# A change to a kernel

A Trainium2 kernel in Tile for eight cores. Each change is traced through the code before it is run; then its result is given, and at the end why.

## The reference

~~~python
import numpy as np
import jax
import jax.numpy as jnp
def _softmax(x, axis=-1):
    return jax.nn.softmax(x, axis=axis)
def _gelu(x):
    return jax.nn.gelu(x, approximate=True)
def _silu(x):
    return jax.nn.silu(x)
def _sigmoid(x):
    return jax.nn.sigmoid(x)
def _layernorm(x, axis=-1, eps=1e-05):
    m = jnp.mean(x, axis=axis, keepdims=True)
    v = jnp.var(x, axis=axis, keepdims=True)
    return (x - m) / jnp.sqrt(v + eps)
def _scatter_add(tgt, idx, src, axis=0):
    return tgt.at[idx].add(src)
def _segment_sum(src, seg, n):
    return jax.ops.segment_sum(src, seg, n)
kernel_name = 'mk_prb_d1_jaxref_r4_0c5936'
def setup_float32(seed: int=0):
    np.random.seed(seed)
    _w = jnp.asarray
    def _L0_attn_setup():
        import jax, jax.numpy as jnp
        import numpy as np
        HIDDEN = 512
        KEY = 512
        EPS = 1e-05
        key = jax.random.key(0)
        k1, k2, k3 = jax.random.split(key, 3)
        B, S = (4, 512)
        x = jax.random.normal(k1, (B, S, HIDDEN), dtype=jnp.float32)
        bq = 1.0 / np.sqrt(HIDDEN)
        qkv = jax.random.uniform(k2, (HIDDEN, KEY * 3), minval=-bq, maxval=bq, dtype=jnp.float32)
        bo = 1.0 / np.sqrt(KEY)
        o_proj = jax.random.uniform(k3, (KEY, HIDDEN), minval=-bo, maxval=bo, dtype=jnp.float32)
        gamma = jnp.ones((HIDDEN,), dtype=jnp.float32)
        beta = jnp.zeros((HIDDEN,), dtype=jnp.float32)
        return {'x': x, 'qkv': qkv, 'o_proj': o_proj, 'gamma': gamma, 'beta': beta}
    _L0_attn_in = _L0_attn_setup()
    def _L0_ffn_setup():
        import jax, jax.numpy as jnp
        import numpy as np
        def _sparsify_2to4(h):
            B, S, I = h.shape
            g = h.reshape(B, S, I // 4, 4)
            a = jnp.abs(g)
            _, idx = jax.lax.top_k(a, 2)
            pos = jnp.arange(4)
            mask = (pos == idx[..., 0:1]) | (pos == idx[..., 1:2])
            return (g * mask.astype(g.dtype)).reshape(B, S, I)
        key = jax.random.key(0)
        k1, k2, k3, k4 = jax.random.split(key, 4)
        B, S, H, I = (4, 512, 512, 2048)
        x = jax.random.normal(k1, (B, S, H), dtype=jnp.float32)
        w_gate = jax.random.normal(k2, (H, I), dtype=jnp.float32) / np.sqrt(H)
        w_up = jax.random.normal(k3, (H, I), dtype=jnp.float32) / np.sqrt(H)
        w_down = jax.random.normal(k4, (I, H), dtype=jnp.float32) / np.sqrt(I)
        return {'x': x, 'w_gate': w_gate, 'w_up': w_up, 'w_down': w_down}
    _L0_ffn_in = _L0_ffn_setup()
    _d = {'L0_attn_x': _L0_attn_in['x'], 'L0_attn_qkv': _L0_attn_in['qkv'], 'L0_attn_o_proj': _L0_attn_in['o_proj'], 'L0_attn_gamma': _L0_attn_in['gamma'], 'L0_attn_beta': _L0_attn_in['beta'], 'L0_ffn_w_gate': _L0_ffn_in['w_gate'], 'L0_ffn_w_up': _L0_ffn_in['w_up'], 'L0_ffn_w_down': _L0_ffn_in['w_down']}
    _x0 = _d['L0_attn_x']
    _d['L0_attn_x'] = jax.random.normal(jax.random.fold_in(jax.random.key(0), 1), (1, 2048, 512), dtype=_x0.dtype)
    del _x0
    return _d
def reference_float32(L0_attn_x, L0_attn_qkv, L0_attn_o_proj, L0_attn_gamma, L0_attn_beta, L0_ffn_w_gate, L0_ffn_w_up, L0_ffn_w_down):
    def _L0_attn_ref(x, qkv, o_proj, gamma, beta):
        import jax, jax.numpy as jnp
        import numpy as np
        HIDDEN = 512
        KEY = 512
        EPS = 1e-05
        residual = x
        mu = jnp.mean(x, axis=-1, keepdims=True)
        var = jnp.mean((x - mu) ** 2, axis=-1, keepdims=True)
        x_norm = (x - mu) / jnp.sqrt(var + EPS) * gamma + beta
        q = x_norm @ qkv[:, :KEY]
        k = x_norm @ qkv[:, KEY:2 * KEY]
        v = x_norm @ qkv[:, 2 * KEY:]
        scale = 1.0 / jnp.sqrt(jnp.float32(KEY))
        scores = jnp.einsum('bsk,btk->bst', q, k) * scale
        S_len = x.shape[1]
        causal = jnp.tril(jnp.ones((S_len, S_len), dtype=bool))
        scores = jnp.where(causal[None], scores, -jnp.inf)
        attn = jax.nn.softmax(scores, axis=-1)
        out = attn @ v
        out = out @ o_proj
        return out + residual
    def _L0_ffn_ref(x, w_gate, w_up, w_down):
        import jax, jax.numpy as jnp
        import numpy as np
        def _sparsify_2to4(h):
            B, S, I = h.shape
            g = h.reshape(B, S, I // 4, 4)
            a = jnp.abs(g)
            _, idx = jax.lax.top_k(a, 2)
            pos = jnp.arange(4)
            mask = (pos == idx[..., 0:1]) | (pos == idx[..., 1:2])
            return (g * mask.astype(g.dtype)).reshape(B, S, I)
        h = jax.nn.silu(jnp.einsum('bsh,hi->bsi', x, w_gate)) * jnp.einsum('bsh,hi->bsi', x, w_up)
        h_sparse = _sparsify_2to4(h)
        return jnp.einsum('bsi,ih->bsh', h_sparse, w_down)
    x = L0_attn_x
    xn = _layernorm(x, axis=-1)
    x = x + _L0_attn_ref(xn, L0_attn_qkv, L0_attn_o_proj, L0_attn_gamma, L0_attn_beta) + _L0_ffn_ref(xn, L0_ffn_w_gate, L0_ffn_w_up, L0_ffn_w_down)
    return x
_drawn_inputs = setup_float32
def setup_float32(seed=0):
    import zlib
    import numpy as np
    out = dict(_drawn_inputs(seed))
    spreads = {'L0_attn_gamma': (1.0, 0.6), 'L0_attn_beta': (0.0, 0.526)}
    factors = {'L0_attn_qkv': 3.124, 'L0_attn_o_proj': 2.993}
    for name, (base, spread) in spreads.items():
        noise = np.random.default_rng([zlib.crc32(name.encode()), seed]).standard_normal(out[name].shape)
        drawn = base * np.exp(spread * noise) if base else spread * noise
        out[name] = jnp.asarray(drawn.astype(out[name].dtype))
    for name, factor in factors.items():
        out[name] = (out[name] * factor).astype(out[name].dtype)
    return out
def setup_inputs():
    return {k: jnp.asarray(v).astype(jnp.bfloat16) for k, v in setup_float32(0).items()}
def reference(**inputs):
    out = reference_float32(**{k: v.astype(jnp.float32) for k, v in inputs.items()})
    return jax.tree.map(lambda v: v.astype(jnp.bfloat16), out)
~~~

## The kernel

This version passes the check below.

~~~python
from concourse import mybir
import concourse.bass as bass
from concourse.libnrt import PhysicalAddress
from concourse.replica_groups import get_dma_mask_from_physical, logical_to_physical_core_id
F32 = mybir.dt.float32
BF16 = mybir.dt.bfloat16
I32 = mybir.dt.int32
ALU = mybir.AluOpType
ACTF = mybir.ActivationFunctionType
ENG = mybir.EngineType
AX = mybir.AxisListType
C = 8
R = 256
H = 512
KC = H // 128
NB = 16
ENGINES = 8
EPS = 1e-5
NEG = -1e30
SCALE = 1.0 / (512.0 ** 0.5)
BANKS = [[0], [1], [2], [3, 5], [4, 6, 7]]
PIECES = [[(0, 256), (256, 512)], [(0, 256), (256, 384), (384, 512)]]
def input_shard_spec():
    return {}
def kernel(tc, ins, outs):
    nc = tc.nc
    x = ins["L0_attn_x"].rearrange("a (r c) h -> (a c) r h", c=C)
    qkv, wo = ins["L0_attn_qkv"], ins["L0_attn_o_proj"]
    gam, bet = ins["L0_attn_gamma"], ins["L0_attn_beta"]
    w_gate, w_up, w_down = ins["L0_ffn_w_gate"], ins["L0_ffn_w_up"], ins["L0_ffn_w_down"]
    out = outs[0].rearrange("a (t r c) h -> (a t) r c h", t=2, c=C)
    with (
        tc.sbuf_pool(name="once", bufs=1) as P,
        tc.sbuf_pool(name="work", bufs=2) as W,
        tc.psum_pool(name="ps", bufs=5) as PS,
        tc.psum_pool(name="pf", bufs=3) as PF,
    ):
        walls = [P.tile([128, C, 256], BF16, name=n) for n in ("wall_a", "wall_v")]
        zT_all = [
            P.tile([128, C, 16, KC, 8], BF16, name="zT_all0"),
            P.tile([128, C, KC, 128], BF16, name="zT_all1"),
        ]
        z_all = [P.tile([128, 8, H], BF16, name=f"z_all{t}") for t in range(2)]
        o_tiles = [[P.tile([128, C, 256], BF16, name=f"o_all{t}{n}") for n in range(2)] for t in range(2)]
        rows = P.tile([128, 2, H], BF16, name="rows")
        gb = P.tile([2 * KC, 128], BF16, name="gb")
        wg = [P.tile([128, KC, 512], BF16, name=f"wg{g}") for g in range(4)]
        wu = [P.tile([128, KC, 512], BF16, name=f"wu{g}") for g in range(4)]
        wd = [P.tile([128, 4, H], BF16, name=f"wd{g}") for g in range(4)]
        def load_w(eng, tiles, w, g, k0=0, k1=KC):
            return eng.dma_start(
                out=tiles[g][:, k0:k1, :],
                in_=w[k0 * 128:k1 * 128, g * 512:(g + 1) * 512].rearrange("(k p) i -> p k i", p=128),
            )
        load_w(nc.scalar, wg, w_gate, 0, 0, 2)
        pid = nc.sync.partition_id()
        xt = P.tile([128, 2, H], BF16, name="xt")
        for t in range(2):
            nc.sync.dma_start(
                out=xt[:, t, :],
                in_=x[bass.ds(pid, 1), t * 128:(t + 1) * 128, :].rearrange("c r h -> (c r) h"),
            )
        hb = nc.sync.snap(pid // 2)
        half = nc.sync.snap(pid % 2)
        wqv = P.tile([128, 2, 512], BF16, name="wqv")
        wk = P.tile([128, 2, 512], BF16, name="wk")
        wos = P.tile([128, KC, 256], BF16, name="wos")
        nc.sync.dma_start(out=wqv[:, 0, :], in_=qkv[bass.ds(hb * 128, 128), 0:512])
        for a in range(2):
            nc.sync.dma_start(out=wk[:, a, :], in_=qkv[bass.ds(half * 256 + a * 128, 128), 512:1024])
        def load_gu(g):
            return load_w(nc.sync, wg, w_gate, g), load_w(nc.sync, wu, w_up, g)
        def load_d(g):
            return nc.sync.dma_start(out=wd[g][:], in_=w_down[g * 512:(g + 1) * 512, :].rearrange("(p e) h -> p e h", e=4))
        def hold(inst, producer, why):
            tc.add_manual_dep(
                inst.ins, producer.ins.name,
                mybir.DependencyInfo(mybir.DependencyClass.Sync, mybir.DependencyReason.DATA), reason=why,
            )
        groups = [list(range(C))]
        with (
            tc.collective(
                replica_groups=groups,
                shared_outs=[v[:] for v in walls + zT_all + z_all] + [v[:] for w in o_tiles for v in w],
                sems=7 + len(PIECES[0]) + len(PIECES[1]),
            ) as cc,
            tc.manual_schedule(engines={ENG.PE, ENG.SP, ENG.Pool, ENG.DVE, ENG.Activation}),
        ):
            nc.sync.dma_start(out=wqv[:, 1, :], in_=qkv[bass.ds(hb * 128, 128), 1024:1536])
            for i, v in enumerate((gam, bet)):
                nc.sync.dma_start(out=gb[4 * i:4 * i + 4, :], in_=v.rearrange("(k p) -> k p", k=KC))
            load_w(nc.sync, wg, w_gate, 0, 2, 4)
            load_w(nc.sync, wu, w_up, 0)
            for i, v in enumerate((gam, bet)):
                nc.sync.dma_start(out=rows[:, i, :], in_=v.rearrange("(a h) -> a h", a=1).broadcast_to([128, H]))
            nc.sync.dma_start(
                out=wos[:],
                in_=wo[:, bass.ds(half * 256, 256)].rearrange("(k p) o -> p k o", p=128),
            )
            load_w(nc.sync, wg, w_gate, 1)
            load_w(nc.sync, wu, w_up, 1)
            V, G = nc.vector, nc.gpsimd
            sent, o_sems = cc.sems[6], iter(cc.sems[7:])
            iw = P.tile([128, 128], F32, name="iw")
            ip = P.tile([128, 1], I32, name="ip")
            nc.gpsimd.iota(iw[:], pattern=[[1, 128]], base=0, channel_multiplier=0, allow_small_or_imprecise_dtypes=True)
            nc.gpsimd.iota(ip[:], pattern=[[0, 1]], base=0, channel_multiplier=1)
            ipa = P.tile([128, 1], I32, name="ipa")
            ipb = P.tile([128, 1], I32, name="ipb")
            ipf = P.tile([128, 1], F32, name="ipf")
            key = P.tile([128, 1], F32, name="key")
            keyb = P.tile([128, 1], F32, name="keyb")
            onesq = P.tile([128, 128], BF16, name="onesq")
            V.memset(onesq[:], 1.0)
            ramp = P.tile([128, 512], BF16, name="ramp")
            V.memset(ramp[:], 0.0)
            epsb = P.tile([128, 2], F32, name="epsb")
            V.memset(epsb[:, 0:1], EPS)
            V.memset(epsb[:, 1:2], EPS * EPS)
            ident = P.tile([128, 128], BF16, name="ident")
            V.tensor_copy(out=ipf[:], in_=ip[:])
            V.tensor_scalar(out=ident[:], in0=iw[:], scalar1=ipf[:], scalar2=None, op0=ALU.is_equal)
            V.tensor_scalar(out=ipa[:], in0=ip[:], scalar1=15, scalar2=3, op0=ALU.bitwise_and, op1=ALU.logical_shift_left)
            V.tensor_scalar(out=ipb[:], in0=ip[:], scalar1=4, scalar2=None, op0=ALU.logical_shift_right)
            V.tensor_copy(out=key[:], in_=ipa[:])
            V.tensor_copy(out=keyb[:], in_=ipb[:])
            V.tensor_tensor(out=key[:], in0=key[:], in1=keyb[:], op=ALU.add)
            mask8 = P.tile([128, 16, 8], BF16, name="mask8")
            V.tensor_scalar(
                out=mask8[:].rearrange("p t c -> p (t c)"), in0=iw[:], scalar1=key[:], scalar2=NEG, op0=ALU.is_lt, op1=ALU.mult
            )
            pidg = nc.gpsimd.partition_id()
            mask = P.tile([128, 2, 32], BF16, name="mask")
            nc.gpsimd.memset(mask[:, 0, 16:32], 0.0)
            nc.gpsimd.memset(mask[:, 1, 0:16], NEG)
            for j in range(2):
                nc.gpsimd.tensor_copy(
                    out=mask[:, j, 16 * j:16 * j + 16], in_=mask8[:, :, bass.ds(pidg, 1)].rearrange("p t c -> p (t c)")
                )
            stats = P.tile([128, 3, 6], F32, name="stats")
            mv = P.tile([128, 2, 2], F32, name="mv")
            sd = P.tile([128, 2], F32, name="sd")
            rs = P.tile([128, 4, 2], F32, name="rs")
            ratio = P.tile([128, 2], BF16, name="ratio")
            nmr = P.tile([128, 2], F32, name="nmr")
            y = P.tile([128, 2, H], BF16, name="y")
            xn = P.tile([128, 2, H], BF16, name="xn")
            resid = P.tile([128, 2, H], F32, name="resid")
            mean, var = mv[:, :, 0], mv[:, :, 1]
            def rstd(t, i, j):
                V.bn_aggr(out=mv[:, t, :], in_=stats[:, i:j, :])
                nc.scalar.activation(out=sd[:, t:t + 1], in_=var[:, t:t + 1], func=ACTF.Sqrt, bias=epsb[:, 0:1])
            def normalise(t):
                V.reciprocal(out=rs[:, 0, t:t + 1], in_=sd[:, t:t + 1])
                V.tensor_scalar(
                    out=xn[:, t, :], in0=xt[:, t, :], scalar1=mean[:, t:t + 1], scalar2=rs[:, 0, t:t + 1],
                    op0=ALU.subtract, op1=ALU.mult,
                )
            V.bn_stats(out=stats[:, 0, :], in_=xt[:, 0, :])
            rstd(0, 0, 1)
            V.bn_stats(out=stats[:, 1, :], in_=xt[:, 1, 0:256])
            normalise(0)
            V.bn_stats(out=stats[:, 2, :], in_=xt[:, 1, 256:512])
            def transpose4(src, evac, pool=PF, tag="pf"):
                ps = pool.tile([128, KC, 128], BF16, name=tag, tag=tag)
                for k in range(KC):
                    nc.tensor.transpose(ps[:, k, :], src(k), ident[:])
                evac(ps)
            wT = P.tile([128, 4, KC, 128], BF16, name="wT")
            def wt(i, src, evac):
                transpose4(lambda k: src[:, k * 128:(k + 1) * 128], lambda ps: evac(out=wT[:, i, :, :], in_=ps[:]), PS, "sc")
            idle = PS.tile([128, 512], F32, name="sc", tag="sc")
            for _ in range(9):
                nc.tensor.matmul(idle[:], onesq[:], ramp[:], start=True, stop=True)
            xnT = P.tile([128, KC, R], BF16, name="xnT")
            zT = [P.tile([128, 16, KC, 8], BF16, name="zT0"), P.tile([128, KC, 128], BF16, name="zT1")]
            zT_rows = [zT[0][:].rearrange("p r k b -> p k b r"), zT[1][:]]
            xqT = P.tile([128, KC, R], BF16, name="xqT")
            def rows_T(t):
                transpose4(
                    lambda k: xn[:, t, k * 128:(k + 1) * 128],
                    lambda ps: V.tensor_copy(out=xnT[:, :, t * 128:(t + 1) * 128], in_=ps[:]),
                )
            wt(0, wqv[:, 0, :], nc.scalar.copy)
            rstd(1, 1, 3)
            wt(1, wk[:, 0, :], nc.scalar.copy)
            rows_T(0)
            wt(2, wk[:, 1, :], nc.scalar.copy)
            normalise(1)
            wt(3, wqv[:, 1, :], V.tensor_copy)
            psg = PS.tile([128, 2 * KC], BF16, name="sc", tag="sc")
            nc.tensor.transpose(psg[:], gb[:], ident[0:2 * KC, 0:2 * KC])
            nc.scalar.activation(out=rs[:, 2, :], in_=var, func=ACTF.Sqrt, bias=epsb[:, 1:2], scale=1.0 + EPS)
            warm = P.tile([128, 1], F32, name="warm")
            nc.scalar.activation(out=warm[:], in_=epsb[:, 0:1], func=ACTF.Silu)
            pa = PS.tile([128, 256], F32, name="sc", tag="sc")
            def query_slice():
                for a in range(2):
                    for k in range(KC):
                        nc.tensor.matmul(pa[:, a * 128:(a + 1) * 128], wT[:, 0, k, :], wT[:, 1 + a, k, :], start=k == 0, stop=k == KC - 1)
            hidden = {0: (P.tile([128, 4, R], BF16, name="h0"), W.tile([128, 4, R], BF16, name="a", tag="a"))}
            gates0 = [PF.tile([128, 2, R], F32, name="pf", tag="pf") for _ in range(2)]
            def gate0(k0, e2, r):
                for e in range(2):
                    for k in (k0, k0 + 1):
                        nc.tensor.matmul(
                            gates0[e2][:, e, r], wg[0][:, k, 2 * e2 + e::4], xnT[:, k, r],
                            start=(k, r.start, e) == (0, 0, 0), stop=k == KC - 1, skip_group_check=True,
                        )
            for k0, e2 in ((0, 0), (0, 1), (2, 0)):
                gate0(k0, e2, slice(0, 128))
            rows_T(1)
            gate0(2, 1, slice(0, 128))
            query_slice()
            for e2 in range(2):
                for k0 in (0, 2):
                    gate0(k0, e2, slice(128, R))
            V.reciprocal(out=rs[:, 2, :], in_=rs[:, 2, :])
            V.tensor_tensor(out=ratio[:], in0=sd[:], in1=rs[:, 2, :], op=ALU.mult)
            ratios = P.tile([128, 2, 128], BF16, name="ratios")
            V.tensor_copy(out=ratios[:], in_=ratio[:, :, None].broadcast_to([128, 2, 128]))
            gbc = P.tile([128, 2 * KC], F32, name="gbc")
            V.tensor_copy(out=gbc[:], in_=psg[:])
            gsc = P.tile([128, KC], F32, name="gsc")
            V.tensor_scalar(out=gsc[:], in0=gbc[:, 0:KC], scalar1=SCALE, scalar2=None, op0=ALU.mult)
            psr = PS.tile([128, R], F32, name="sc", tag="sc")
            for t in range(2):
                nc.tensor.matmul(psr[:, t * 128:(t + 1) * 128], ratios[:, t, :], ident[:], start=True, stop=True)
            ratioT = P.tile([128, R], BF16, name="ratioT")
            V.tensor_copy(out=ratioT[:], in_=psr[:])
            for t in range(2):
                src, by = xnT[:, :, t * 128:(t + 1) * 128], ratioT[:, None, t * 128:(t + 1) * 128].broadcast_to([128, KC, 128])
                if t == 0:
                    src, by = (v.rearrange("p k (b r) -> p k b r", r=16) for v in (src, by))
                V.tensor_tensor(out=zT_rows[t], in0=src, in1=by, op=ALU.mult)
            V.tensor_scalar(out=rs[:, 3, :], in0=rs[:, 0, :], scalar1=1.0, scalar2=None, op0=ALU.add)
            V.scalar_tensor_tensor(out=nmr[:], in0=mean, scalar=-1.0, in1=rs[:, 0, :], op0=ALU.mult, op1=ALU.mult)
            def second_norm(t):
                yf = W.tile([128, H], F32, name="yf", tag="yf")
                V.scalar_tensor_tensor(
                    out=yf[:], in0=xt[:, t, :], scalar=mean[:, t:t + 1], in1=rows[:, 0, :], op0=ALU.subtract, op1=ALU.mult
                )
                V.scalar_tensor_tensor(
                    out=y[:, t, :], in0=yf[:], scalar=rs[:, 2, t:t + 1], in1=rows[:, 1, :], op0=ALU.mult, op1=ALU.add
                )
            wmine = P.tile([128, 2, 256], BF16, name="wmine")
            def value_slice():
                ps = PS.tile([128, 256], F32, name="sc", tag="sc")
                for k in range(KC):
                    nc.tensor.matmul(ps[:], wT[:, 3, k, :], wos[:, k, :], start=k == 0, stop=k == KC - 1)
                nc.scalar.copy(out=wmine[:, 1, :], in_=ps[:])
            def exchange_weights(i):
                inc = cc.remote_dma_broadcast_einops(walls[i][:], wmine[:, i, :], remote_sem=cc.sems[i], repeat="R p f -> S p R f")
                cc.wait_inc(cc.sems[i], inc, acquire=[walls[i][:]])
            def exchange_keys(t):
                inc = cc.remote_dma_broadcast_einops(
                    zT_all[t][:].rearrange("p c r k b -> p c (r k b)" if t == 0 else "p c k r -> p c (k r)"),
                    zT[t][:].rearrange("p r k b -> p (r k b)" if t == 0 else "p k r -> p (k r)"),
                    remote_sem=cc.sems[2 + t], repeat="R p f -> S p R f",
                )
                cc.wait_inc(cc.sems[2 + t], inc, acquire=[zT_all[t][:]])
            def queries(t):
                for k in range(KC):
                    q = xqT[:, k, t * 128:(t + 1) * 128]
                    G.tensor_scalar(
                        out=q.rearrange("p (b r) -> p b r", r=16) if t == 0 else q, in0=zT_rows[t][:, k],
                        scalar1=gbc[:, k:k + 1], scalar2=gbc[:, KC + k:KC + k + 1], op0=ALU.mult, op1=ALU.add,
                    )
            hs = [P.tile([128, 4, R], BF16, name=f"hs{g}") for g in range(4)]
            marks, counts = {}, {}
            def gate(g, e2):
                if e2 == 0:
                    hidden[g] = (P.tile([128, 4, R], BF16, name=f"h{g}"), W.tile([128, 4, R], BF16, name="a", tag="a"))
                pg = PF.tile([128, 2, R], F32, name="pf", tag="pf")
                project(pg, wg[g], e2)
                return silu(pg)
            def silu(pg):
                s = W.tile([128, 2, R], F32, name="s", tag="s")
                nc.scalar.activation(out=s[:], in_=pg[:], func=ACTF.Silu)
                return s
            def project(ps, w, e2):
                for e in range(2):
                    for k in range(KC):
                        nc.tensor.matmul(ps[:, e, :], w[:, k, 2 * e2 + e::4], xnT[:, k, :], start=k == 0, stop=k == KC - 1)
            def up(g, e2, s):
                pu = PS.tile([128, 2, R], F32, name="sc", tag="sc")
                project(pu, wu[g], e2)
                marks[g, e2] = V.tensor_tensor(out=hidden[g][0][:, 2 * e2:2 * e2 + 2, :], in0=s[:], in1=pu[:], op=ALU.mult)
            def gate_up(g, e2):
                up(g, e2, gate(g, e2))
            def magnitude(g, e2):
                h, a = hidden[g]
                nc.scalar.activation(out=a[:, 2 * e2:2 * e2 + 2, :], in_=h[:, 2 * e2:2 * e2 + 2, :], func=ACTF.Abs)
            def compare(g):
                _, a = hidden[g]
                c = W.tile([128, 6, R], BF16, name="c", tag="c")
                counts[g] = (c, W.tile([128, 4, R], BF16, name="t", tag="t"), W.tile([128, 4, R], BF16, name="n", tag="n"))
                V.tensor_tensor(out=c[:, 1:4, :], in0=a[:, 0:3, :], in1=a[:, 1:4, :], op=ALU.is_ge)
                yield
                V.tensor_tensor(out=c[:, 4:6, :], in0=a[:, 0:2, :], in1=a[:, 2:4, :], op=ALU.is_ge)
                yield
                V.tensor_tensor(out=c[:, 0, :], in0=a[:, 0, :], in1=a[:, 3, :], op=ALU.is_lt)
                yield
            def select(g, adds, engs):
                h, _ = hidden[g]
                c, t, n = counts[g]
                adds[0].tensor_tensor(out=t[:, 0:2, :], in0=c[:, 1:3, :], in1=c[:, 4:6, :], op=ALU.add)
                yield
                adds[1].tensor_tensor(out=t[:, 2:4, :], in0=c[:, 4:6, :], in1=c[:, 2:4, :], op=ALU.add)
                yield
                V.tensor_tensor(out=n[:, 0:2, :], in0=t[:, 0:2, :], in1=c[:, 0:2, :], op=ALU.is_gt)
                V.tensor_tensor(out=n[:, 2, :], in0=t[:, 2, :], in1=c[:, 3, :], op=ALU.is_le)
                V.tensor_tensor(out=n[:, 3, :], in0=t[:, 3, :], in1=c[:, 0, :], op=ALU.is_le)
                for e2, eng in enumerate(engs):
                    sl = slice(2 * e2, 2 * e2 + 2)
                    eng.tensor_tensor(out=hs[g][:, sl, :], in0=n[:, sl, :], in1=h[:, sl, :], op=ALU.mult)
                yield
            zK = P.tile([128, KC, 8, C, 16], BF16, name="zK")
            def block_keys(b, k):
                src = zT_all[0][:, :, :, k, b] if b < 8 else zK[:, k, b - 8, :, :]
                return src.rearrange("p c r -> p (c r)")
            def relay(ks, copy):
                for k in ks:
                    copy(out=zK[:, k, :, :, :], in_=zT_all[1][:, :, k, :].rearrange("p c (b r) -> p b c r", r=16))
            load_gu(2)
            load_gu(3)
            silus = [silu(v) for v in gates0]
            nc.scalar.copy(out=wmine[:, 0, :], in_=pa[:])
            exchange_weights(0)
            for t in range(2):
                exchange_keys(t)
            for t in range(2):
                queries(t)
            for e2 in range(2):
                up(0, e2, silus[e2])
            value_slice()
            for e2 in range(2):
                magnitude(0, e2)
            for t in range(2):
                second_norm(t)
            silus = [gate(1, e2) for e2 in range(2)]
            up(1, 0, silus[0])
            magnitude(1, 0)
            list(compare(0))
            up(1, 1, silus[1])
            magnitude(1, 1)
            hold(load_d(0), marks[1, 1], "weights behind the exchanges")
            load_d(1)
            list(select(0, (V, V), (G, G)))
            def exchange_values(t):
                inc = cc.remote_dma_broadcast_einops(
                    z_all[t][:],
                    y[:, t, :], remote_sem=cc.sems[4 + t], repeat="R (b t) h -> S (R t) b h", sizes={"b": 8, "t": 16},
                )
                cc.wait_inc(cc.sems[4 + t], inc, acquire=[z_all[t][:]])
            exchange_values(0)
            exchange_weights(1)
            for t in range(2):
                G.tensor_scalar(
                    out=resid[:, t, :], in0=xt[:, t, :], scalar1=rs[:, 3, t:t + 1], scalar2=nmr[:, t:t + 1], op0=ALU.mult, op1=ALU.add
                )
            gate_up(2, 0)
            magnitude(2, 0)
            list(compare(1))
            gate_up(2, 1)
            hold(load_d(2), marks[2, 1], "weights between the exchanges")
            load_d(3)
            magnitude(2, 1)
            list(select(1, (V, V), (G, G)))
            exchange_values(1)
            gate_up(3, 0)
            magnitude(3, 0)
            list(compare(2))
            gate_up(3, 1)
            relay((2,), G.tensor_copy)
            list(select(2, (V, V), (G, G)))
            qT = P.tile([128, KC, R], BF16, name="qT")
            for k2 in range(KC):
                pq = PS.tile([128, R], F32, name="sc", tag="sc")
                for k in range(KC):
                    nc.tensor.matmul(
                        pq[:], walls[0][:, 2 * k + k2 // 2, (k2 % 2) * 128:(k2 % 2) * 128 + 128], xqT[:, k, :],
                        start=k == 0, stop=k == KC - 1,
                    )
                nc.scalar.activation(out=qT[:, k2, :], in_=pq[:], func=ACTF.Copy, scale=gsc[:, k2:k2 + 1])
            magnitude(3, 1)
            relay((0, 3), nc.scalar.copy)
            relay((1,), V.tensor_copy)
            parts = compare(3)
            next(parts)
            nc.scalar.activation(out=warm[:], in_=epsb[:, 0:1], func=ACTF.Exp)
            mx2 = P.tile([128, 2, R], BF16, name="mx2")
            mx = P.tile([128, R], BF16, name="mx")
            rmax = P.tile([128, 2], F32, name="rmax")
            nmax = P.tile([128, 2, 128], BF16, name="nmax")
            pT = [P.tile([128, 512], BF16, name=f"pT{i}") for i in range(5)]
            psum2 = P.tile([128, NB // 2, R], BF16, name="psum2")
            pair, pexp, bank = {}, {}, {}
            for i, pairs in enumerate(BANKS):
                o = 0
                for m in pairs:
                    bank[m] = i, o
                    o += 2 * (R - 32 * m)
            sbank = {}
            def scores(m):
                i, o = bank[m]
                w = R - 32 * m
                if o == 0:
                    sbank[i] = PS.tile([128, 512], F32, name="sc", tag="sc")
                pair[m] = sbank[i][:, o:o + 2 * w].rearrange("p (j w) -> p j w", j=2)
                pexp[m] = pT[i][:, o:o + 2 * w].rearrange("p (j w) -> p j w", j=2)
                for k in range(KC):
                    for j in range(2):
                        b = 2 * m + j
                        nc.tensor.matmul(
                            pair[m][:, j, 16 * j:], block_keys(b, k), qT[:, k, 16 * b:],
                            start=k == 0 and o == 0 and j == 0, stop=False, skip_group_check=True,
                        )
                nc.tensor.matmul(pair[m][:, :, 0:32], ident[:], mask[:], start=False, stop=False, skip_group_check=True)
            def running_max(m):
                if m == 0:
                    V.tensor_copy(out=mx2[:], in_=pair[m])
                else:
                    V.tensor_tensor(out=mx2[:, :, 32 * m:], in0=pair[m], in1=mx2[:, :, 32 * m:], op=ALU.max)
            for i, pairs in enumerate(BANKS):
                for m in pairs:
                    scores(m)
                for m in pairs:
                    running_max(m)
                if i in (1, 2):
                    next(parts)
            V.tensor_tensor(out=mx[:], in0=mx2[:, 0, :], in1=mx2[:, 1, :], op=ALU.max)
            selected = select(3, (V, V), (G, G))
            next(selected)
            acc = {}
            def columns(t, j):
                if (t, j) not in acc:
                    lo, hi = PIECES[t][j]
                    if t == 0:
                        full = PF.tile([128, H], F32, name="pf", tag="pf")
                        for i, (a, b) in enumerate(PIECES[0]):
                            acc[0, i] = [full[:, a:b], i == 0]
                    else:
                                                acc[t, j] = [PS.tile([128, hi - lo], F32, name="sc", tag="sc")[:], True]
                ps, first = acc[t, j]
                acc[t, j][1] = False
                return ps, first
            def down(g, t, j):
                lo, hi = PIECES[t][j]
                for e in range(4):
                    ps, first = columns(t, j)
                    nc.tensor.matmul(
                        ps, hs[g][:, e, t * 128:(t + 1) * 128], wd[g][:, e, lo:hi], start=first, stop=False, skip_group_check=True,
                    )
            uT = P.tile([128, KC, R], BF16, name="uT")
            def oproj(t, j):
                lo, hi = PIECES[t][j]
                for k in range(KC):
                    nc.tensor.matmul(
                        columns(t, j)[0], uT[:, k, t * 128:(t + 1) * 128], walls[1][:, 2 * k + lo // 256, lo % 256:lo % 256 + hi - lo],
                        start=False, stop=False, skip_group_check=True,
                    )
            def pcols(b, t):
                lo, hi = max(16 * b, 128 * t), 128 * (t + 1)
                m, j = b // 2, b % 2
                return pexp[m][:, j, lo - 32 * m:hi - 32 * m], lo - 128 * t
            rinv = P.tile([128, 2, 128], F32, name="rinv")
            def row_sums(t):
                psb = sums[:, 256 + 128 * t:384 + 128 * t]
                if t == 0:
                    parts = [pcols(b, 0) for b in range(8)]
                else:
                    parts = [(psum2[:, m, max(32 * m, 128):256], max(32 * m - 128, 0)) for m in (0, 4, 6)]
                for i, (p, lo) in enumerate(parts):
                    nc.tensor.matmul(psb[:, lo:], onesq[:], p, start=False, stop=i == len(parts) - 1, skip_group_check=True)
                V.reciprocal(out=rinv[:, t, :], in_=psb)
            def attend(t, pv, ks):
                blocks = [b for b in range(NB) if 16 * b < 128 * (t + 1)]
                for k in ks:
                    for b in blocks:
                        p, lo = pcols(b, t)
                        nc.tensor.matmul(
                            pv[:, k - ks[0], lo:], z_all[b // 8][:, b % 8, k * 128:(k + 1) * 128], p,
                            start=k == ks[0] and b == 0, stop=b == blocks[-1], skip_group_check=True,
                        )
            def values(t, pv, ks):
                for i in range(0, len(ks), 2):
                    V.tensor_tensor(
                        out=uT[:, ks[i]:ks[i] + 2, t * 128:(t + 1) * 128], in0=pv[:, i:i + 2, :],
                        in1=rinv[:, t:t + 1, :].broadcast_to([128, 2, 128]), op=ALU.mult,
                    )
            down(0, 0, 0)
            down(0, 0, 1)
            down(1, 0, 0)
            pm = PF.tile([128, 2, 128], BF16, name="pf", tag="pf")
            for t in range(2):
                nc.tensor.transpose(pm[:, t, :], mx[:, t * 128:(t + 1) * 128], ident[:])
            V.tensor_reduce(out=rmax[:], in_=pm[:], axis=AX.X, op=ALU.max)
            for t in range(2):
                V.tensor_scalar(
                    out=nmax[:, t, :], in0=rmax[:, t:t + 1].broadcast_to([128, 128]), scalar1=-1.0, scalar2=None, op0=ALU.mult
                )
            for _ in selected:
                pass
            down(1, 0, 1)
            sums = PF.tile([128, H], F32, name="pf", tag="pf")
            acc[1, 0] = [sums[:, 0:256], True]
            down(0, 1, 0)
            top = PF.tile([128, 128], F32, name="pf", tag="pf")
            nc.tensor.matmul(top[:], nmax[:, 1, :], ident[:], start=True, stop=True)
            tops = P.tile([128, 128], BF16, name="tops")
            nc.scalar.copy(out=tops[:], in_=top[:])
            for m in range(4):
                n = 128 - 32 * m
                nc.tensor.matmul(
                    pair[m][:, :, 0:n], nmax[:, 0, :], ident[:, None, 32 * m:].broadcast_to([128, 2, n]),
                    start=False, stop=True, skip_group_check=True,
                )
                nc.scalar.activation(out=pexp[m][:, :, 0:n], in_=pair[m][:, :, 0:n], func=ACTF.Exp)
            down(1, 1, 0)
            def exp_tile1(ms):
                for m in ms:
                    lo = max(128 - 32 * m, 0)
                    n = R - 32 * m - lo
                    V.tensor_tensor(
                        out=pair[m][:, :, lo:], in0=pair[m][:, :, lo:], in1=tops[:, None, 128 - n:].broadcast_to([128, 2, n]), op=ALU.add
                    )
                for m in ms:
                    lo = max(128 - 32 * m, 0)
                    if m < 4 or m == 5:
                        nc.scalar.activation(out=pexp[m][:, :, lo:], in_=pair[m][:, :, lo:], func=ACTF.Exp)
                    elif m == 7:
                        nc.scalar.activation(out=pT[4][:, 0:448], in_=sbank[4][:, 0:448], func=ACTF.Exp)
            for m in range(3):
                exp_tile1((m,))
            row_sums(0)
            pv = PF.tile([128, KC, 128], F32, name="pf", tag="pf")
            attend(0, pv, (0, 1, 2, 3))
            values(0, pv, (0, 1, 2, 3))
            exp_tile1((3, 5))
            def sum_pairs(eng, ms):
                for m in ms:
                    lo = max(128 - 32 * m, 0)
                    eng.tensor_tensor(out=psum2[:, m, 32 * m + lo:], in0=pexp[m][:, 0, lo:], in1=pexp[m][:, 1, lo:], op=ALU.add)
            def sum_more(eng, m, step, lo):
                eng.tensor_tensor(out=psum2[:, m, lo:], in0=psum2[:, m, lo:], in1=psum2[:, m + step, lo:], op=ALU.add)
            sum_pairs(G, (0, 1, 2))
            sum_more(G, 0, 1, 128)
            def gather_route(arm):
                rank = arm.logical % C
                to = PhysicalAddress.from_phys(logical_to_physical_core_id(arm.logical - rank))
                engines = [i for i in range(16) if get_dma_mask_from_physical(arm.pa.phys, to.phys) >> i & 1]
                return rank, to, sum(1 << i for i in engines[:ENGINES])
            def send(t, j):
                lo, hi = PIECES[t][j]
                n = lo // 256
                omine = P.tile([128, hi - lo], BF16, name=f"omine{t}{j}")
                V.tensor_tensor(out=omine[:], in0=columns(t, j)[0], in1=resid[:, t, lo:hi], op=ALU.add)
                o, s = o_tiles[t][n], next(o_sems)
                part = o[:, :, lo - 256 * n:hi - 256 * n]
                for arm in tc.SwitchCoreId([ENG.Pool, ENG.SP], n=128):
                    me, to, mask = gather_route(arm)
                    cc.remote_dma(
                        part[:, me, :], omine[:], remote_sem=s, local_sem=sent,
                        pid=to.pnc, routing_id=to.rid, dma_engine_mask=mask,
                    )
                    cc.wait_inc(
                        sent, ENGINES, acquire_for_writing=[omine[:]], block_collective=(t, hi) == (1, H),
                    )
                    if me == 0:
                        cc.wait_inc(s, C * ENGINES, acquire=[part])
                        if hi % 256 == 0:
                            nc.sync.dma_start(out=out[t, :, :, 256 * n:hi], in_=o[:])
            for j in range(2):
                down(2, 0, j)
            for j in range(2):
                down(3, 0, j)
                oproj(0, j)
                send(0, j)
                if j == 0:
                    down(2, 1, 0)
                    exp_tile1((4, 6, 7))
                    down(0, 1, 1)
                    sum_pairs(G, (3, 5))
                    sum_more(G, 2, 1, 128)
                    sum_more(G, 0, 2, 128)
            sum_pairs(V, (4, 6, 7))
            sum_more(V, 4, 1, 160)
            sum_more(V, 6, 1, 224)
            for ks in ((0, 1), (2, 3)):
                pv = PS.tile([128, 2, 128], F32, name="sc", tag="sc")
                attend(1, pv, ks)
                if ks[0] == 0:
                    row_sums(1)
                values(1, pv, ks)
            for j in range(len(PIECES[1])):
                for g in range((3, 1, 0)[j], 4):
                    down(g, 1, j)
                oproj(1, j)
                send(1, j)
~~~

## The check

Each version is built for the chip and then run in the instruction-level simulator with its race detector on. The run must end, and the outputs must be finite and agree with the reference within bounds. A version can fail by a data race, a semaphore race, a deadlock, NaN or inf, wrong values, a read of memory that it has not written, or a refusal by the build. The simulator fills memory that was never written with NaN and refuses most reads of bytes that still belong to an earlier tile. Tile gives a tile its slot at its first write; tiles of one tag take their slots in the order in which the code first writes them, while other ready work may be reordered; a deadlock over slots is found when the kernel is built.

## Change 1, to the kernel above

~~~diff
--- before.py
+++ after.py
@@ -43,7 +43,7 @@
         z_all = [P.tile([128, 8, H], BF16, name=f"z_all{t}") for t in range(2)]
         o_tiles = [[P.tile([128, C, 256], BF16, name=f"o_all{t}{n}") for n in range(2)] for t in range(2)]
         rows = P.tile([128, 2, H], BF16, name="rows")
-        gb = P.tile([2 * KC, 128], BF16, name="gb")
+        gb = P.tile([128, 128], BF16, name="gb")
         wg = [P.tile([128, KC, 512], BF16, name=f"wg{g}") for g in range(4)]
         wu = [P.tile([128, KC, 512], BF16, name=f"wu{g}") for g in range(4)]
         wd = [P.tile([128, 4, H], BF16, name=f"wd{g}") for g in range(4)]
@@ -87,10 +87,11 @@
             tc.manual_schedule(engines={ENG.PE, ENG.SP, ENG.Pool, ENG.DVE, ENG.Activation}),
         ):
             nc.sync.dma_start(out=wqv[:, 1, :], in_=qkv[bass.ds(hb * 128, 128), 1024:1536])
+            load_w(nc.sync, wg, w_gate, 0, 2, 4)
+            load_w(nc.sync, wu, w_up, 0)
+            nc.gpsimd.memset(gb[:], 0.0)
             for i, v in enumerate((gam, bet)):
                 nc.sync.dma_start(out=gb[4 * i:4 * i + 4, :], in_=v.rearrange("(k p) -> k p", k=KC))
-            load_w(nc.sync, wg, w_gate, 0, 2, 4)
-            load_w(nc.sync, wu, w_up, 0)
             for i, v in enumerate((gam, bet)):
                 nc.sync.dma_start(out=rows[:, i, :], in_=v.rearrange("(a h) -> a h", a=1).broadcast_to([128, H]))
             nc.sync.dma_start(
@@ -188,8 +189,6 @@
             wt(2, wk[:, 1, :], nc.scalar.copy)
             normalise(1)
             wt(3, wqv[:, 1, :], V.tensor_copy)
-            psg = PS.tile([128, 2 * KC], BF16, name="sc", tag="sc")
-            nc.tensor.transpose(psg[:], gb[:], ident[0:2 * KC, 0:2 * KC])
             nc.scalar.activation(out=rs[:, 2, :], in_=var, func=ACTF.Sqrt, bias=epsb[:, 1:2], scale=1.0 + EPS)
             warm = P.tile([128, 1], F32, name="warm")
             nc.scalar.activation(out=warm[:], in_=epsb[:, 0:1], func=ACTF.Silu)
@@ -219,20 +218,22 @@
             V.tensor_tensor(out=ratio[:], in0=sd[:], in1=rs[:, 2, :], op=ALU.mult)
             ratios = P.tile([128, 2, 128], BF16, name="ratios")
             V.tensor_copy(out=ratios[:], in_=ratio[:, :, None].broadcast_to([128, 2, 128]))
-            gbc = P.tile([128, 2 * KC], F32, name="gbc")
-            V.tensor_copy(out=gbc[:], in_=psg[:])
-            gsc = P.tile([128, KC], F32, name="gsc")
-            V.tensor_scalar(out=gsc[:], in0=gbc[:, 0:KC], scalar1=SCALE, scalar2=None, op0=ALU.mult)
             psr = PS.tile([128, R], F32, name="sc", tag="sc")
             for t in range(2):
                 nc.tensor.matmul(psr[:, t * 128:(t + 1) * 128], ratios[:, t, :], ident[:], start=True, stop=True)
             ratioT = P.tile([128, R], BF16, name="ratioT")
             V.tensor_copy(out=ratioT[:], in_=psr[:])
+            psg = PS.tile([128, 2 * KC], F32, name="sc", tag="sc")
+            nc.tensor.matmul(psg[:], gb[:], ident[:, 0:2 * KC], start=True, stop=True)
+            gbc = P.tile([128, 2 * KC], F32, name="gbc")
+            gsc = P.tile([128, KC], F32, name="gsc")
             for t in range(2):
                 src, by = xnT[:, :, t * 128:(t + 1) * 128], ratioT[:, None, t * 128:(t + 1) * 128].broadcast_to([128, KC, 128])
                 if t == 0:
                     src, by = (v.rearrange("p k (b r) -> p k b r", r=16) for v in (src, by))
                 V.tensor_tensor(out=zT_rows[t], in0=src, in1=by, op=ALU.mult)
+            V.tensor_copy(out=gbc[:], in_=psg[:])
+            V.tensor_scalar(out=gsc[:], in0=gbc[:, 0:KC], scalar1=SCALE, scalar2=None, op0=ALU.mult)
             V.tensor_scalar(out=rs[:, 3, :], in0=rs[:, 0, :], scalar1=1.0, scalar2=None, op0=ALU.add)
             V.scalar_tensor_tensor(out=nmr[:], in0=mean, scalar=-1.0, in1=rs[:, 0, :], op0=ALU.mult, op1=ALU.mult)
             def second_norm(t):
~~~

### Trace

1. Hunks, in order.
   - `gb` grows from `[2 * KC, 128]` to `[128, 128]` BF16.
   - The two weight loads (`wg[0]` k 2..4, `wu[0]`) move ahead of the `gb` loads on SP, and `nc.gpsimd.memset(gb[:], 0.0)` is added.
   - The early `psg` tile (BF16, tag "sc") and its transpose go.
   - `psg` returns after `ratioT` as `[128, 8]` F32, filled by a matmul of `gb` and `ident[:, 0:2 * KC]`.
   - The writes of `gbc` and `gsc` on DVE move behind the two `zT_rows` multiplies.

2. Space for `gb`. A row is 128 × 2 = 256 bytes in both shapes, and an SBUF tile with fewer partitions reserves its bytes on all 128 anyway. The per-partition total does not change.

3. Does the new matmul compute the old transpose? A matmul is `lhsT.T @ rhs`, as the Trainium skill's TensorE page states. Here `lhsT` is `gb`, K=128 and M=128, and `rhs` is `ident[:, 0:8]`, K=128 and N=8. Output (p, j) is the sum over q of gb[q, p]·ident[q, j], which is gb[j, p]. For j=0, 3 that is gamma chunks 0 and 3; for j=4, 7 it is beta chunks 0 and 3. The layout `gbc[:, k]` and `gbc[:, KC + k]` stays as `queries` expects. Each sum holds one bf16 value plus zeros, so F32 holds it exactly.

4. The contraction now reads rows 8..127 of `gb`. Could NaN from unwritten memory enter through 0·NaN? The memset covers `gb[:]`, all 128 rows. The DMAs then write 4*0..4 and 4*1..8, so rows 0..7 get gamma and beta. Every byte has a writer before the matmul.

5. Memset and DMA overlap on rows 0..7, on Pool and SP. Can the memset land last? The memset precedes the loop in the code and both name `gb`, so Tile records a write-after-write dependency and gives the DMA a semaphore wait on the memset. The matmul depends on both DMAs and the memset in the same way. Manual scheduling fixes queue order; the kernel already relies on tracked dependencies inside it, as with Pool's `ip` read by DVE. The bytes are ordered.

6. Can SP's new wait close a cycle? The memset is the first Pool instruction written in that block, ahead of both `iota` calls, and it has no input. SP waits for it with only loads queued behind. No Pool work ahead of it needs those loads, so the wait ends. The moved weight loads keep their destinations: `wg[0]` k 2..4 is disjoint from the scalar queue's k 0..2, and their readers (`gate0`, `up`) come later.

7. Legality. Stationary and moving operands are both BF16 in SBUF, partition start 0, and the output is F32 PSUM of 32 bytes per partition in its own bank, with `start=True, stop=True`. DVE reads `psg`, its single PSUM input, into `gbc`. Pool touches only SBUF.

8. Slots of "sc", five of them, by first write. Now: `idle` 0, four `wt` tiles 1..4, `pa` 0, `psr` 1, `psg` 2, then `pu(0,0)` and `pu(0,1)` on 3 and 4, then the value slice. Before: `psg` 0, `pa` 1, `psr` 2, then the same tiles in the same order. The count up to there is still eight.

9. Do the new reuses wait in a circle? `pa` follows `idle`, which only PE touches. `psr` needs the `wt(0)` copy and `psg` the `wt(1)` copy, both early on Activation. If the value slice takes `pa`'s slot, it waits for `nc.scalar.copy(out=wmine[:, 0, :], in_=pa[:])`. On Activation that comes after the two `silu(v) for v in gates0`, whose matmuls precede the value slice on PE. A tile that takes `psr`'s slot needs the `ratioT` copy and one that takes `psg`'s slot the `gbc` copy, both earlier on DVE. Every wait points backwards.

10. Readers of the moved `gbc` and `gsc`. `queries(t)` on Pool and the `qT` activation with `scale=gsc[:, k2:k2 + 1]` are both written after the new copies. On DVE, `gsc` reads `gbc` from the instruction just ahead; DVE's drain alone does not make that safe, but Tile tracks this dependency and supplies the wait. The `zT_rows` multiplies read neither name. `psg` has no remaining earlier reader.

11. Weighing. No fault was found. The riskiest access is the full 128-row read of `gb` by the matmul, closed by `nc.gpsimd.memset(gb[:], 0.0)` written ahead of the row DMAs. The forecast is that the version passes.

Verdict before the run: it passes the check (chance of passing: 94 in 100).

### Result

The version passed the check.

## Why change 1 passed

A near version gave wrong values:

~~~text
AssertionError: relative error 7.733041e-01 > 2e-2
assert 0.7733040558204266 < 0.02
~~~

From that version to this one:

~~~diff
--- before.py
+++ after.py
@@ -90,4 +90,5 @@
             load_w(nc.sync, wg, w_gate, 0, 2, 4)
             load_w(nc.sync, wu, w_up, 0)
+            nc.gpsimd.memset(gb[:], 0.0)
             for i, v in enumerate((gam, bet)):
                 nc.sync.dma_start(out=gb[4 * i:4 * i + 4, :], in_=v.rearrange("(k p) -> k p", k=KC))
@@ -104,5 +105,4 @@
             iw = P.tile([128, 128], F32, name="iw")
             ip = P.tile([128, 1], I32, name="ip")
-            nc.gpsimd.memset(gb[:], 0.0)
             nc.gpsimd.iota(iw[:], pattern=[[1, 128]], base=0, channel_multiplier=0, allow_small_or_imprecise_dtypes=True)
             nc.gpsimd.iota(ip[:], pattern=[[0, 1]], base=0, channel_multiplier=1)
~~~

The place most easily broken is the overlap of `nc.gpsimd.memset(gb[:], 0.0)` with the two loads into `gb[4 * i:4 * i + 4, :]`. The memset covers all 128 rows, including rows 0 to 7 that receive gamma and beta. Tile orders overlapping writes as the code writes them, so the one written last stays. Here the memset stands before the loop: zeros first, then gamma and beta. Rows 8 to 127 stay zero and add nothing to the matmul of `gb` and `ident[:, 0:2 * KC]`.

In the near version the memset stood after the loads, just before the `iota` calls. The same tracking then ordered the loads first and the memset second. By the code, `gbc` becomes all zero, `gsc` too, so `queries` writes zeros to `xqT` and `qT` is zero. The scores then hold only the mask and attention is a plain causal average: finite but wrong, which fits `relative error 7.733041e-01 > 2e-2`. The message names no tensor, so this chain is likely rather than shown, but the memset's place is the only difference. `rows` has its own loads and keeps the value path right in both.

The deciding rule, that Tile keeps write-after-write order by the code, comes from Tile's dependency tracking, seen in the code and fitting the message.

On a chip. No chip run of this version is shown, and a pass in the simulator leaves that open.

The trace in hindsight. The forecast was right. Steps 4 and 5 decided it: every byte of `gb` has a writer, and the memset is written ahead of the loads, so it cannot erase them. No conclusion proved false here; step 6's "only loads queued behind" leaves out the later stores to `out` on SP, which change nothing, since the memset needs no input. The "sc" recount holds: eight tiles before `pu(0,0)` in both versions, with `pa`, `psr` and `psg` on slots 0, 1 and 2 now. The result settles the doubts about the SP wait on Pool in step 6 and the slot reuse in step 9, as far as the check goes. No step rested on left-out lines; step 5 relied on Tile's tracking of overlapping writes under manual scheduling, which the two runs bear out.

To carry over. When a whole-tile memset is added to pad a tile that loads fill in part, check that it is written before those loads: Tile's ordering prevents the race either way, but a memset written after them erases the data.
